# A change to a kernel

A Trainium2 kernel in raw Bass. Each change is traced through the code before it is run; then its result is given, and at the end why.

## The inputs

From the reference program:

~~~python
kernel_name = 'mk_seq_postln_d2_jaxref_r8_ea76f7'
~~~

The reference program's inputs, by name, type and shape:

~~~text
L0_attn_inputs: float32 [4, 512, 128]
L0_attn_ln_gamma: float32 [128]
L0_attn_ln_beta: float32 [128]
L0_attn_Wq: float32 [16, 16]
L0_attn_bq: float32 [16]
L0_attn_Wk: float32 [16, 16]
L0_attn_bk: float32 [16]
L0_attn_Wv: float32 [16, 16]
L0_attn_bv: float32 [16]
L0_attn_Wp: float32 [16, 16]
L0_attn_u_bias: float32 [8, 16]
L0_attn_v_bias: float32 [8, 16]
L0_attn_Wo: float32 [128, 128]
L0_attn_bo: float32 [128]
L0_ffn_rms_w: float32 [128]
L0_ffn_gate_w: float32 [8, 128]
L0_ffn_W1: float32 [8, 128, 512]
L0_ffn_b1: float32 [8, 512]
L0_ffn_W2: float32 [8, 512, 128]
L0_ffn_b2: float32 [8, 128]
L1_attn_W_in: float32 [128, 512]
L1_attn_b_in: float32 [512]
L1_attn_conv_w: float32 [256, 1, 3]
L1_attn_conv_b: float32 [256]
L1_attn_Wa: float32 [256, 256]
L1_attn_ba: float32 [256]
L1_attn_Wb: float32 [256, 256]
L1_attn_bb: float32 [256]
L1_attn_Wc: float32 [256, 256]
L1_attn_bc: float32 [256]
L1_attn_Wo: float32 [256, 128]
L1_attn_bo: float32 [128]
L1_attn_gamma: float32 [128]
L1_attn_beta: float32 [128]
L1_ffn_router_w: float32 [128, 14]
L1_ffn_w1: float32 [14, 128, 256]
L1_ffn_b1: float32 [14, 256]
L1_ffn_w2: float32 [14, 256, 128]
L1_ffn_b2: float32 [14, 128]
~~~

## The kernel

This version passes the check below. Parts that the changes do not touch are left out, as marked.

~~~python
from contextlib import ExitStack
import numpy as np
import concourse.bass as bass
from concourse import mybir
from concourse.alu_op_type import AluOpType as ALU
F32 = mybir.dt.float32
I32 = mybir.dt.int32
U32 = mybir.dt.uint32
ACT = mybir.ActivationFunctionType
AX = mybir.AxisListType
P = 128
B, S, D = 4, 512, 128
TB = S // P
NTOK = B * TB
H, DH = 8, 16
HG = 4
NG = H // HG
SCALE = float(D) ** -0.5
E0, F0 = 8, 512
E1, F1 = 14, 256
INNER = 256
NC = INNER // P
RING = 3
def slot_tiles(experts):
    most = (B * S + experts * (P - 1)) // P
    return -(-most // RING) * RING
NT0, NT1 = slot_tiles(E0), slot_tiles(E1)
WW0 = F0 + F0 + F0 // P + D
WW1 = F1 + F1 + F1 // P + D
def columns(fields):
    at, out = 0, {}
    for name, width in fields:
        out[name] = (at, width)
        at += width
    return out, at
FIELDS_A = [("ident", P), ("tri", P), ("wq", P), ("wk0", P), ("wk1", P), ("wv", P), ("m1_0", P), ("m1_1", P),
            ("m2_0", P), ("m2_1", P), ("wp", P), ("pem", H), ("gamma", 1), ("beta", 1), ("bq", 1), ("v", 1), ("pmask", 2),
            ("bk0", 1), ("bk1", 1), ("u0", 1), ("u1", 1), ("v0", 1), ("v1", 1), ("bv", D), ("bo", D), ("wo", D)]
FIELDS_T = [("cos0", S), ("cos1", S), ("sin0", S), ("sin1", S), ("ka0", S), ("ka1", S), ("kb0", S), ("kb1", S)]
FIELDS_B = [("upper", P), ("ones", P), ("rms", D), ("gate", E0), ("router", E1), ("bo1", D),
            ("rev0", NTOK * E0), ("rev1", NTOK * E1), ("run0", NTOK * E0), ("run1", NTOK * E1),
# ... lines 42 to 45 left out
COL_A, WIDE_A = columns(FIELDS_A)
COL_T, WIDE_T = columns(FIELDS_T)
COL_B, WIDE_B = columns(FIELDS_B)
def plan_attention():
    jobs, plan = [], []
    def job(name, *where):
        jobs.append((name, *where))
        plan.append(("job", len(jobs) - 1))
    def projections(b):
        return [("stats", b), ("normz", b), ("job", "zT", b), ("job", "q", b), ("job", "k", b, 0), ("job", "k", b, 1),
                ("job", "v", b), ("job", "t1", b, 0), ("job", "t2", b, 0), ("job", "t1", b, 1),
                ("job", "t2", b, 1), ("job", "corr", b)]
    def put(event):
        if event[0] == "job":
            job(*event[1:])
        else:
            plan.append(event)
# ... lines 63 to 65 left out
    units = B * TB * H
    waiting = {}
    per = TB * H
    for b in range(1, B):
        for n, e in enumerate(projections(b)):
            waiting.setdefault((b - 1) * per + 2 * n + (2 if n == 0 else 6), []).append(e)
    for n in range(NTOK):
        at = H * (n + 1)
        waiting.setdefault(at + 1, []).append(("norm", n))
        waiting.setdefault(at + 2, []).append(("job", "ctxT", n))
        waiting.setdefault(at + 4, []).append(("job", "out", n))
        if n % TB == TB - 1:
            b = n // TB
            waiting.setdefault(at + 5, []).append(("post", b))
            waiting.setdefault(at + 8, []).append(("post2", b))
            waiting.setdefault(at + 11, []).append(("rms", b))
            waiting.setdefault(at + 12, []).append(("job", "xT", b))
            waiting.setdefault(at + 14, []).append(("job", "logits", b))
    plan.append(("score", 0))
    plan.append(("score", 1))
    for u in range(units + 16):
        if u < units:
            plan.append(("probs", u))
        if u + 2 < units:
            plan.append(("score", u + 2))
        for e in waiting.pop(u, []):
            put(e)
        if 1 <= u <= units:
            plan.append(("values", u - 1))
    assert not waiting, waiting
    return jobs, plan
def plan_recurrence():
    steps = [("P", 0)]
    for b in range(B):
        if b + 1 < B:
            steps.append(("P", b + 1))
        steps.append(("G", b))
        steps.append(("O", b))
    return steps
def build(nc, x_in, ca_in, ct_in, cb_in, wp0_in, wp1_in, out):
    jobs, plan = plan_attention()
    number = {j: k for k, j in enumerate(jobs)}
    power = {e: k + 1 for k, e in enumerate(e for e in plan if e[0] in ("stats", "post", "rms"))}
    variance = {e: k + 1 for k, e in enumerate(e for e in plan if e[0] in ("stats", "post"))}
    xs = [nc.dram_tensor(f"slots_in_{l}", (n * P, D), F32, kind="Internal").ap() for l, n in ((0, NT0), (1, NT1))]
    ys = [nc.dram_tensor(f"slots_out_{l}", (n * P, D), F32, kind="Internal").ap() for l, n in ((0, NT0), (1, NT1))]
    x_view = x_in.rearrange("b (t p) d -> p (b t) d", p=P)
    out_view = out.rearrange("b (t p) d -> p (b t) d", p=P)
    with ExitStack() as ctx:
        def sb(name, shape, dt=F32):
            return ctx.enter_context(nc.sbuf_tensor(name, shape, dt))
        def sem(name):
            return ctx.enter_context(nc.semaphore(name))
        bank = [ctx.enter_context(nc.psum_tensor(f"bank{i}", [P, 512], F32)) for i in range(8)]
        ca = sb("ca", [P, WIDE_A])
        cb = sb("cb", [P, WIDE_B])
        def A(name, rows=slice(None)):
            at, w = COL_A[name]
            return ca[rows, at:at + w]
        def C(name, a=0, n=None, rows=slice(None)):
            at, w = COL_B[name]
            return cb[rows, at + a:at + a + (w - a if n is None else n)]
        QW = S + 1
# ... lines 129 to 131 left out
        def part(at, w):
            return rest[:, at:at + 2 * NG * w].rearrange("p (r g q) -> p r g q", r=2, g=NG)
        qa = part(0, QW)
        qb = part(2 * NG * QW, S)
        ka = part(2 * NG * (QW + S), S)
        kb = part(2 * NG * (QW + 2 * S), S)
        wp1 = arena1[:, 0:E1 * WW1]
        def T(name):
            at, w = COL_T[name]
            return ct[:, at:at + w]
        PJ = S + 2
        REC = NC * (2 * PJ + 5 * S * 2 + 2 * S)
        arena2 = sb("arena2", [P, max(E0 * WW0, REC)])
        wp0 = arena2[:, 0:E0 * WW0]
        xa = sb("xa", [P, NTOK, D])
        xb = sb("xb", [P, NTOK, D])
        xc = sb("xc", [P, NTOK, D])
        z = sb("z", [P, TB, D])
        xnT = sb("xnT", [P, S])
        qvT = sb("qvT", [P, 2, QW])
        vv = sb("vv", [P, 2, TB, D])
        corr = sb("corr", [P, 2, TB, H])
        t1 = sb("t1", [P, S])
        t2 = sb("t2", [P, S])
        work = sb("work", [P, 4 * S])
        prob = work[:, 0:2 * S].rearrange("p (r k) -> p r k", r=2)
        probT = work[:, 2 * S:4 * S].rearrange("p (r k) -> p r k", r=2)
        hT = work[:, 0:RING * F0].rearrange("p (r f) -> p r f", r=RING)
        yb = work[:, RING * F0:RING * (F0 + D)].rearrange("p (r d) -> p r d", r=RING)
        cn = sb("cn", [P, D])
        cT = sb("cT", [P, P])
        col = sb("col", [P, 8])
        pm1 = sb("pm1", [P, H])
        nmax = sb("nmax", [P, 2, 1])
        rsum = sb("rsum", [P, 2, H])
        rinv = sb("rinv", [P, H])
        st = sb("st", [P, TB, 6])
        mv = sb("mv", [P, 2, TB, 2])
        rstd = sb("rstd", [P, 3, TB])
# ... lines 171 to 175 left out
        zeros = sb("zeros", [P, 512])
# ... lines 177 to 186 left out
        def rec(*dims):
            n = int(np.prod(dims))
            v = arena2[:, rec_at[0]:rec_at[0] + n]
            rec_at[0] += n
            names = "abc"[:len(dims)]
            return v.rearrange(f"p ({' '.join(names)}) -> p {' '.join(names)}", **{k: d for k, d in zip(names, dims)})
# ... lines 193 to 215 left out
        s_v = sem("s_v")
# ... lines 217 to 219 left out
        s_exp = sem("s_exp")
        s_pT = sem("s_pT")
        s_pTs = sem("s_pTs")
        s_pv = sem("s_pv")
        s_job = sem("s_job")
        s_out = sem("s_out")
        s_q = sem("s_q")
        s_norm = sem("s_norm")
        s_var = sem("s_var")
        s_sq = sem("s_sq")
        s_rt = sem("s_rt")
# ... lines 231 to 263 left out
        s_lg3 = sem("s_lg3")
        s_fin = sem("s_fin")
        s_store = sem("s_store")
        MISC = [bank[6], bank[7]]
        SB_ = [bank[0], bank[1]]
        DA, PT = bank[2], bank[3]
        CTX = [bank[4], bank[5]]
        def uof(u):
            n, h = divmod(u, H)
            b, i = divmod(n, TB)
            g, j = divmod(h, HG)
            return b, i, h, g, j, n
        def bq_ready(b, g):
            return 2 * (NG * b + g) + 2
# ... lines 278 to 292 left out
                def load(m, r):
                    eng.wait_ge(s_xT[l], m - RING + 1)
                    eng.dma_start(xt[:, r, :], xs[l][bass.ds(m * P, P), :]).then_inc(s_xload[l][r], 16)
                def store(m, r):
                    eng.wait_ge(s_yb[l], m + 1)
                    eng.dma_start(ys[l][bass.ds(m * P, P), :], yb[:, r, :]).then_inc(s_ystore[l][r], 16)
# ... lines 299 to 329 left out
            def rsqrt(var, dst, width, scale, eps, need):
                eng.wait_ge(*need)
                if steps[0]:
                    eng.wait_ge(s_gstep, steps[0])
                eng.tensor_scalar(dst, var, scale, eps, ALU.mult, ALU.add).then_inc(s_gstep, 1)
                steps[0] += 1
                eng.wait_ge(s_gstep, steps[0])
                eng.tensor_tensor(dst, dst, half[:, 0:width], ALU.pow).then_inc(s_pow, 1)
# ... lines 338 to 350 left out
            def move(l, rows_from, ready):
                eng.wait_ge(s_zs, 16 * ((NT0 + NT1) // 3))
                eng.wait_ge(*ready)
                for t in range(NTOK):
                    eng.indirect_dma_start(xs[l][:, :], bass.IndirectOffsetOnAxis(ap=pos[:, t:t + 1], axis=0),
                                           rows_from[:, t, :], None).then_inc(s_disp[l], 16)
                for r in range(RING):
                    eng.wait_ge(s_ystore[l][r], 16 * ((NT0, NT1)[l] // RING))
                for t in range(NTOK):
                    eng.indirect_dma_start(xa[:, t, :], None, ys[l][:, :],
                                           bass.IndirectOffsetOnAxis(ap=pos[:, t:t + 1], axis=0))\
                       .then_inc(s_gath[l][t // TB], 16)
# ... lines 363 to 393 left out
        def _(eng):
            for kind, *w in plan:
                if kind == "score":
                    u = w[0]
                    b, i, h, g, j, n = uof(u)
                    eng.wait_ge(s_fixed, u + 1)
                    if u >= 2:
                        eng.wait_ge(s_pT, u - 1)
                    if h == 0 and n >= 2:
                        eng.wait_ge(s_norm, n - 1)
                    eng.activation(prob[:, u % 2, :], SB_[u % 2][:, :], ACT.Exp, bias=nmax[:, u % 2, :],
                                   accum_out=rsum[:, n % 2, h:h + 1]).then_inc(s_exp, 1)
                elif kind == "probs":
                    u = w[0]
                    eng.wait_ge(s_pT, u + 1)
                    if u >= 2:
                        eng.wait_ge(s_pv, u - 1)
                    eng.activation(probT[:, u % 2, :], PT[:, :], ACT.Copy).then_inc(s_pTs, 1)
                elif kind == "rms":
                    b = w[0]
# ... lines 414 to 419 left out
            def router_exp(l, E, need):
                eng.wait_ge(s_rt, need)
                eng.activation(rt[1][:, 0:NTOK * E], rt[0][:, 0:NTOK * E], ACT.Exp).then_inc(s_rte, 1)
            def experts(l, nt, F, func):
                CH = F // P
                def tile(m, r, first):
                    eng.wait_ge(s_h[l], m + 1)
                    if not first:
                        eng.wait_ge(s_y[l], m - (RING - 1))
                    for c in range(CH):
                        eng.activation(hT[:, r, c * P:(c + 1) * P], bank[r][:, c * P:(c + 1) * P], func,
                                       bias=wbuf[:, r, 2 * F + c:2 * F + c + 1]).then_inc(s_act[l], 1)
# ... lines 432 to 438 left out
            for kind, b in plan_recurrence():
# ... lines 440 to 452 left out
                elif kind == "G":
                    for c in range(NC):
                        for q, (dst, f, bias) in enumerate(((ga, ACT.Sigmoid, "ba"), (gb, ACT.Sigmoid, "bb"),
# ... lines 456 to 464 left out
                            eng.activation(dst[:, r, c, :], bank[4 + (3 * (NC * b + c) + q) % 2][:, :], f,
                                           bias=C(bias, c, 1)).then_inc(s_ract, 1)
            router_exp(1, E1, 5)
            experts(1, NT1, F1, ACT.Gelu)
        @block.tensor
        def _(eng):
            ident = A("ident")
            eng.wait_ge(s_ca, 16)
            for kind, *w in plan:
                if kind == "score":
                    u = w[0]
                    b, i, h, g, j, n = uof(u)
                    rows = slice(32 * j, 32 * j + 32)
                    if u >= 2:
                        eng.wait_ge(s_exp, u - 1)
                    if u >= 1:
                        eng.wait_ge(s_diag, u)
                    if i == 0 and j == 0:
                        eng.wait_ge(s_q, bq_ready(b, g))
                    lhs = slice(i * P, (i + 1) * P)
                    r = b % 2
                    if i:
                        eng.matmul(SB_[u % 2][:, 0:i * P], qa[rows, r, g, lhs], ka[rows, r, g, 0:i * P],
                                   start=True, stop=True)
                    eng.matmul(SB_[u % 2][:, i * P:S], qb[rows, r, g, lhs], kb[rows, r, g, i * P:S],
                               start=True, stop=True)
                    eng.matmul(DA[:, 0:P], qa[rows, r, g, lhs], ka[rows, r, g, i * P:(i + 1) * P],
                               start=True, stop=True).then_inc(s_score, 1)
                elif kind == "probs":
                    u = w[0]
                    eng.wait_ge(s_exp, u + 1)
                    if u >= 1:
                        eng.wait_ge(s_pTs, u)
                    for t in range(TB):
                        mm = eng.transpose(PT[:, t * P:(t + 1) * P], prob[:, u % 2, t * P:(t + 1) * P], ident)
                    mm.then_inc(s_pT, 1)
                elif kind == "values":
                    u = w[0]
                    b, i, h, g, j, n = uof(u)
                    eng.wait_ge(s_pTs, u + 1)
                    if h == 0 and n >= 2:
                        eng.wait_ge(s_norm, n - 1)
                    for t in range(TB):
                        mm = eng.matmul(CTX[n % 2][:, h * DH:(h + 1) * DH], probT[:, u % 2, t * P:(t + 1) * P],
                                        vv[:, b % 2, t, h * DH:(h + 1) * DH], start=(t == 0), stop=(t == TB - 1))
                    mm.then_inc(s_pv, 1)
                elif kind == "job":
                    k = w[0]
                    name, *a = jobs[k]
                    bk = MISC[k % 2]
                    if k >= 2:
                        eng.wait_ge(s_out, k - 1)
                    def after(*other):
                        eng.wait_ge(s_out, number[other] + 1)
                    if name == "pem":
                        mm = eng.matmul(bk[:, 0:H], A("wp"), A("pem"), start=True, stop=True)
# ... lines 521 to 529 left out
                        mm = eng.matmul(bk[:, :], A(f"wk{a[1]}"), xnT[:, :], start=True, stop=True)
                    elif name == "v":
                        after("zT", a[0])
                        for t in range(TB):
                            mm = eng.matmul(bk[:, t * P:(t + 1) * P], xnT[:, t * P:(t + 1) * P], A("wv"),
                                            start=True, stop=True)
                    elif name in ("t1", "t2"):
                        after("q", a[0])
# ... lines 538 to 542 left out
                        for t in range(TB):
                            mm = eng.matmul(bk[:, t * H:(t + 1) * H], qvT[:, a[0] % 2, t * P + 1:(t + 1) * P + 1],
                                            pm1[:, :], start=True, stop=True)
                    elif name == "ctxT":
                        eng.wait_ge(s_norm, a[0] + 1)
                        mm = eng.transpose(bk[:, 0:P], cn[:, :], ident)
                    elif name == "out":
                        after("ctxT", a[0])
                        mm = eng.matmul(bk[:, 0:D], cT[:, :], A("wo"), start=True, stop=True)
                    elif name == "xT":
                        eng.wait_ge(s_xn2, TB * (a[0] + 1))
                        for t in range(TB):
                            mm = eng.transpose(bk[:, t * P:(t + 1) * P], xc[:, a[0] * TB + t, :], ident)
                    elif name == "logits":
                        after("xT", a[0])
                        eng.wait_ge(s_cb, 16)
                        for t in range(TB):
                            mm = eng.matmul(bk[:, t * E0:(t + 1) * E0], xnT2[:, t * P:(t + 1) * P], C("gate"),
                                            start=True, stop=True)
                    mm.then_inc(s_job, 1)
            def counts(l, E):
                eng.wait_ge(s_rt, 4 * l + 2)
                eng.matmul(bank[0][:, 0:NTOK * E], C("upper"), rt[2][:, 0:NTOK * E], start=True, stop=True)\
                   .then_inc(s_rtp, 1)
                eng.matmul(bank[1][:, 0:NTOK * E], C("ones"), rt[2][:, 0:NTOK * E], start=True, stop=True)\
                   .then_inc(s_rtp, 1)
            def experts(l, nt, F):
                CH = F // P
                def transpose(m, r, it):
                    eng.wait_ge(s_xload[l][r], (it + 1) * 16)
                    if not (isinstance(m, int) and m == 0):
                        eng.wait_ge(s_xTs[l], m)
                    eng.transpose(bank[6][:, 0:P], xt[:, r, :], ident).then_inc(s_xT[l], 1)
                def hidden(m, r, first):
                    eng.wait_ge(s_xTs[l], m + 1)
                    eng.wait_ge(s_wb[l], m + 1)
                    if not first:
                        eng.wait_ge(s_act[l], (m - (RING - 1)) * CH)
                    for c in range(CH):
                        mm = eng.matmul(bank[r][:, c * P:(c + 1) * P], wbuf[:, r, c * P:(c + 1) * P], xTs[:, r, :],
                                        start=True, stop=True)
                    mm.then_inc(s_h[l], 1)
                def result(m, r, first):
                    eng.wait_ge(s_act[l], (m + 1) * CH)
                    if not first:
                        eng.wait_ge(s_yb[l], m - (RING - 1))
                    for c in range(CH):
                        mm = eng.matmul(bank[3 + r][:, 0:D], hT[:, r, c * P:(c + 1) * P],
                                        wbuf[:, r, F + c * D:F + (c + 1) * D], start=(c == 0), stop=(c == CH - 1))
                    mm.then_inc(s_y[l], 1)
# ... lines 593 to 662 left out
        def _(eng):
            last = [None]
            tally = {}
            def count(s):
                tally[s.name] = tally.get(s.name, 0) + 1
                last[0] = (s, tally[s.name])
                return s
            def own():
                eng.wait_ge(*last[0])
# ... lines 672 to 675 left out
            def stats(rows, half_, sem_out):
                own()
                for t in range(TB):
                    eng.bn_stats(st[:, t, :], rows(t)).then_inc(count(s_v), 1)
                own()
                for t in range(TB):
                    eng.bn_aggr(mv[:, half_, t, :], st[:, t, :]).then_inc(count(sem_out if t == TB - 1 else s_v), 1)
            def normed(dst, rows, k, sem_each):
                own()
                for t in range(TB):
                    eng.tensor_scalar(dst(t), rows(t), mv[:, k, t, 0:1], rstd[:, k, t:t + 1], ALU.subtract, ALU.mult)\
                       .then_inc(count(sem_each), 1)
            for kind, *w in plan:
# ... lines 689 to 693 left out
                elif kind == "normz":
                    b = w[0]
                    if b:
                        eng.wait_ge(s_job, number[("zT", b - 1)] + 1)
                    eng.wait_ge(s_pow, power[("stats", b)])
                    normed(lambda t: z[:, t, :], lambda t: xa[:, b * TB + t, :], 0, s_z)
                elif kind == "score":
                    u = w[0]
                    b, i, h, g, j, n = uof(u)
                    sc_b = SB_[u % 2]
                    eng.wait_ge(s_score, u + 1)
                    eng.copy_predicated(sc_b[:, i * P:(i + 1) * P], A("tri").bitcast(U32), DA[:, 0:P])\
                       .then_inc(count(s_diag), 1)
                    own()
                    wide = min(P, S - 1 - i * P)
                    eng.scalar_tensor_tensor(out=sc_b[:, i * P + 1:i * P + 1 + wide], in0=A("ident")[:, 0:wide],
                                             scalar=corr[:, b % 2, i, h:h + 1],
                                             in1=sc_b[:, i * P + 1:i * P + 1 + wide],
                                             op0=ALU.mult, op1=ALU.add).then_inc(count(s_v), 1)
                    own()
                    if u >= 2:
                        eng.wait_ge(s_exp, u - 1)
                    eng.tensor_reduce(nmax[:, u % 2, :], sc_b[:, :], AX.X, ALU.max, negate=True)\
                       .then_inc(count(s_fixed), 1)
                elif kind == "norm":
                    n = w[0]
                    eng.wait_ge(s_exp, H * (n + 1))
                    own()
                    eng.reciprocal(rinv[:, :], rsum[:, n % 2, :]).then_inc(count(s_v), 1)
                    own()
                    eng.wait_ge(s_pv, H * (n + 1))
                    if n:
                        eng.wait_ge(s_job, number[("ctxT", n - 1)] + 1)
                    eng.tensor_tensor(cn[:, :].rearrange("p (h d) -> p h d", h=H),
                                      CTX[n % 2][:, 0:D].rearrange("p (h d) -> p h d", h=H),
                                      rinv[:, :].unsqueeze(2).broadcast_to([P, H, DH]), ALU.mult)\
                       .then_inc(count(s_norm), 1)
                elif kind == "post":
                    b = w[0]
# ... lines 733 to 737 left out
                elif kind == "job":
                    k = w[0]
                    name, *a = jobs[k]
                    bk = MISC[k % 2]
                    if name == "xT":
                        b = a[0]
                        eng.wait_ge(s_cb, 16)
                        eng.wait_ge(s_pow, power[("rms", b)])
                        for t in range(TB):
                            eng.scalar_tensor_tensor(out=xc[:, b * TB + t, :], in0=xb[:, b * TB + t, :],
                                                     scalar=rstd[:, 2, t:t + 1], in1=C("rms"),
                                                     op0=ALU.mult, op1=ALU.mult).then_inc(count(s_xn2), 1)
                    own()
                    eng.wait_ge(s_job, k + 1)
                    if name == "pem":
                        eng.tensor_copy(pm1[:, :], bk[:, 0:H]).then_inc(count(s_out), 1)
                    elif name == "zT":
                        if a[0]:
                            eng.wait_ge(s_job, number[("v", a[0] - 1)] + 1)
                        eng.tensor_scalar(xnT[:, :], bk[:, :], A("gamma"), A("beta"), ALU.mult, ALU.add)\
                           .then_inc(count(s_out), 1)
                    elif name == "q":
                        eng.tensor_scalar(qvT[:, a[0] % 2, 0:S], bk[:, :], col[:, 0:1], None, ALU.add)\
                           .then_inc(count(s_out), 1)
                    elif name == "k":
                        b, g = a
# ... lines 764 to 766 left out
                        eng.scalar_tensor_tensor(out=ka[:, b % 2, g, :], in0=bk[:, :], scalar=A(f"bk{g}"),
                                                 in1=T(f"ka{g}"), op0=ALU.add, op1=ALU.add).then_inc(count(s_v), 1)
                        eng.scalar_tensor_tensor(out=kb[:, b % 2, g, :], in0=bk[:, :], scalar=A(f"bk{g}"),
                                                 in1=T(f"kb{g}"), op0=ALU.add, op1=ALU.add).then_inc(count(s_out), 1)
                    elif name == "v":
                        if a[0] >= 2:
                            eng.wait_ge(s_pv, (a[0] - 1) * TB * H)
                        eng.tensor_tensor(vv[:, a[0] % 2, :, :], bk[:, :].rearrange("p (t d) -> p t d", t=TB),
                                          A("bv").unsqueeze(1).broadcast_to([P, TB, D]), ALU.add)\
                           .then_inc(count(s_out), 1)
                    elif name == "t1":
                        eng.scalar_tensor_tensor(out=t1[:, :], in0=bk[:, :], scalar=col[:, 1 + a[1]:2 + a[1]],
                                                 in1=T(f"cos{a[1]}"), op0=ALU.add, op1=ALU.mult)\
                           .then_inc(count(s_out), 1)
                    elif name == "t2":
                        b, g = a
                        r = b % 2
                        eng.tensor_tensor(t2[:, :], bk[:, :], T(f"sin{g}"), ALU.mult).then_inc(count(s_out), 1)
                        own()
                        if b >= 2:
                            eng.wait_ge(s_score, (b - 1) * TB * H)
                        eng.wait_ge(s_set, 4)
                        eng.tensor_tensor(qa[:, r, g, 0:S], t1[:, :], t2[:, :], ALU.add).then_inc(count(s_q), 1)
                        own()
                        eng.tensor_scalar(t2[:, :], qa[:, r, g, 1:S + 1], A("pmask")[:, 0:1], None, ALU.mult)\
                           .then_inc(count(s_v), 1)
                        own()
                        eng.scalar_tensor_tensor(out=qb[:, r, g, :], in0=qa[:, r, g, 0:S], scalar=A("pmask")[:, 1:2],
                                                 in1=t2[:, :], op0=ALU.mult, op1=ALU.add).then_inc(count(s_q), 1)
                    elif name == "corr":
                        eng.tensor_copy(corr[:, a[0] % 2, :, :].rearrange("p t h -> p (t h)"), bk[:, 0:TB * H])\
                           .then_inc(count(s_out), 1)
                    elif name == "ctxT":
                        eng.tensor_copy(cT[:, :], bk[:, 0:P]).then_inc(count(s_out), 1)
                    elif name == "out":
                        eng.wait_ge(s_xbo, a[0] // TB + 1)
                        eng.tensor_tensor(xb[:, a[0], :], bk[:, 0:D], xb[:, a[0], :], ALU.add)\
                           .then_inc(count(s_out), 1)
                    elif name == "xT":
                        if a[0]:
                            eng.wait_ge(s_job, number[("logits", a[0] - 1)] + 1)
                        eng.tensor_copy(xnT2[:, :], bk[:, :]).then_inc(count(s_out), 1)
                    elif name == "logits":
                        b = a[0]
                        eng.tensor_copy(lg[:, b * TB * E0:(b + 1) * TB * E0], bk[:, 0:TB * E0])\
                           .then_inc(count(s_out), 1)
            def route(l, E, nt, width, logits):
                N = NTOK * E
                def ie(v):
                    return v[:, 0:N].rearrange("p (i e) -> p i e", e=E)
                def ei(v):
                    return v[:, 0:N].rearrange("p (e i) -> p i e", e=E)
                def over_e(v):
                    return v.unsqueeze(2).broadcast_to([P, NTOK, E])
# ... lines 821 to 858 left out
                M = nt * E
# ... lines 860 to 883 left out
                def fetch(m, r, first):
                    off = eng.value_load(offs[0:1, bass.ds(m, 1)], min_val=0, max_val=((E0, E1)[l] - 1) * width)
                    if not first:
                        eng.wait_ge(s_y[l], m - (RING - 1))
                        eng.wait_ge(s_yb[l], m - (RING - 1))
                    eng.tensor_copy(wbuf[:, r, 0:width], wp[:, bass.ds(off, width)]).then_inc(s_wb[l], 1)
                def turned(m, r, first):
                    eng.wait_ge(s_xT[l], m + 1)
                    if not first:
                        eng.wait_ge(s_h[l], m - (RING - 1))
                    eng.tensor_copy(xTs[:, r, :], bank[6][:, 0:P]).then_inc(s_xTs[l], 1)
                def result(m, r, turn, first):
                    eng.wait_ge(s_y[l], m + 1)
                    if not first:
                        eng.wait_ge(s_ystore[l][r], turn * 16)
                    eng.wait_ge(s_wb[l], m + 1)
                    eng.tensor_tensor(yb[:, r, :], bank[3 + r][:, 0:D], wbuf[:, r, 2 * F + F // P:width], ALU.add)\
                       .then_inc(s_yb[l], 1)
# ... lines 902 to 915 left out
            def after_experts(l, b, dst, sem_each):
                eng.wait_ge(s_gath[l][b], 16 * TB)
                base = (xb, xb)[l]
                own()
                for t in range(b * TB, (b + 1) * TB):
                    eng.scalar_tensor_tensor(out=dst[:, t, :], in0=xa[:, t, :], scalar=sm[:, 4, t:t + 1],
                                             in1=base[:, t, :], op0=ALU.mult, op1=ALU.add).then_inc(count(s_v), 1)
                stats(lambda t: dst[:, b * TB + t, :], 1, s_var)
                nvar[0] += 1
                npow[0] += 1
                eng.wait_ge(s_pow, npow[0])
                normed(lambda t: dst[:, b * TB + t, :], lambda t: dst[:, b * TB + t, :], 1, sem_each)
# ... lines 928 to 1011 left out
def kernel(**inputs):
# ... lines 1013 to 1018 left out
    k = np.arange(S, dtype=np.float64)
    def diagonal(w, transposed=False):
        m = np.zeros((P, P), f32)
        for h in range(H):
            m[h * DH:(h + 1) * DH, h * DH:(h + 1) * DH] = w.T if transposed else w
        return m
    def column(v):
        return np.reshape(v, (-1, 1))
    def across(v):
        return np.broadcast_to(np.reshape(v, (1, -1)), (P, v.size))
    fa = {"ident": eye, "tri": np.tril(np.ones((P, P), f32)), "wq": diagonal(a["L0_attn_Wq"]),
          "wv": diagonal(a["L0_attn_Wv"]), "wp": diagonal(a["L0_attn_Wp"]),
          "gamma": column(a["L0_attn_ln_gamma"]), "beta": column(a["L0_attn_ln_beta"]),
          "bq": column(np.tile(a["L0_attn_bq"], H)), "v": column(a["L0_attn_v_bias"]),
          "bv": across(np.tile(a["L0_attn_bv"], H)), "bo": across(a["L0_attn_bo"]), "wo": a["L0_attn_Wo"]}
    ft = {}
    pem, pmask = np.zeros((P, H), f32), np.zeros((P, 2), f32)
    for h in range(H):
# ... lines 1037 to 1042 left out
        cos, sin, ka, kb = np.full((P, S), SCALE, f32), np.zeros((P, S), f32), np.zeros((P, S), f32), np.zeros((P, S), f32)
# ... lines 1044 to 1067 left out
    def chunks(w, n):
        return w.reshape(n, P, -1).transpose(1, 0, 2).reshape(P, -1)
# ... lines 1070 to 1077 left out
    for l, (E, nt) in enumerate(((E0, NT0), (E1, NT1))):
        fb[f"rev{l}"] = across(np.tile(np.arange(E, 0, -1), NTOK))
        fb[f"run{l}"] = across(np.tile(np.arange(NTOK) > 0, E))
        fb[f"thr{l}"] = across(np.tile(P * np.arange(NTOK), E))
        fb[f"slot{l}"] = across(np.repeat(np.arange(nt), E))
    def packed(fields, values):
        return np.concatenate([np.asarray(values[n], f32).reshape(P, w) for n, w in fields], axis=1)
    def experts(w1, b1, w2, b2):
        E, _, F = w1.shape
        return np.concatenate([w1.transpose(1, 0, 2), w2.reshape(E, F // P, P, D).transpose(2, 0, 1, 3).reshape(P, E, -1),
                               b1.reshape(E, F // P, P).transpose(2, 0, 1), np.broadcast_to(b2[None], (P, E, D))],
                              axis=2).reshape(P, -1)
# ... lines 1090 to 1094 left out
    args = [nc.dram_tensor(n + "_in", v.shape, F32, kind="ExternalInput").ap() for n, v in arrays.items()]
    args.append(nc.dram_tensor("out", (B, S, D), F32, kind="ExternalOutput").ap())
# ... lines 1097 to 1100 left out
~~~

## The check

Each version is built for the chip and then run in the instruction-level simulator with its race detector on. The run must end, and the outputs must be finite and agree with the reference within bounds. A version can fail by a data race, a semaphore race, a deadlock, NaN or inf, wrong values, a read of memory that it has not written, or a refusal by the build. The simulator fills memory that was never written with NaN and refuses most reads of bytes that still belong to an earlier tile.

## Change 1, to the kernel above

~~~diff
--- before.py
+++ after.py
@@ -21,6 +21,8 @@
 INNER = 256
 NC = INNER // P
 RING = 3
+AHEAD = 3
+HP = 32
 def slot_tiles(experts):
     most = (B * S + experts * (P - 1)) // P
     return -(-most // RING) * RING
@@ -33,9 +35,10 @@
         out[name] = (at, width)
         at += width
     return out, at
-FIELDS_A = [("ident", P), ("tri", P), ("wq", P), ("wk0", P), ("wk1", P), ("wv", P), ("m1_0", P), ("m1_1", P),
+FIELDS_A = [("ident", P), ("tri", P), ("wq", P), ("wk0", P), ("wk1", P), ("wv", 2 * P), ("m1_0", P), ("m1_1", P),
             ("m2_0", P), ("m2_1", P), ("wp", P), ("pem", H), ("gamma", 1), ("beta", 1), ("bq", 1), ("v", 1), ("pmask", 2),
-            ("bk0", 1), ("bk1", 1), ("u0", 1), ("u1", 1), ("v0", 1), ("v1", 1), ("bv", D), ("bo", D), ("wo", D)]
+            ("bk0", 1), ("bk1", 1), ("u0", 1), ("u1", 1), ("v0", 1), ("v1", 1), ("bv", 2 * D), ("bo", D),
+            ("wo0", D), ("wo1", D)]
 FIELDS_T = [("cos0", S), ("cos1", S), ("sin0", S), ("sin1", S), ("ka0", S), ("ka1", S), ("kb0", S), ("kb1", S)]
 FIELDS_B = [("upper", P), ("ones", P), ("rms", D), ("gate", E0), ("router", E1), ("bo1", D),
             ("rev0", NTOK * E0), ("rev1", NTOK * E1), ("run0", NTOK * E0), ("run1", NTOK * E1),
@@ -53,7 +56,7 @@
         plan.append(("job", len(jobs) - 1))
     def projections(b):
         return [("stats", b), ("normz", b), ("job", "zT", b), ("job", "q", b), ("job", "k", b, 0), ("job", "k", b, 1),
-                ("job", "v", b), ("job", "t1", b, 0), ("job", "t2", b, 0), ("job", "t1", b, 1),
+                ("job", "v", b, 0), ("job", "v", b, 1), ("job", "t1", b, 0), ("job", "t2", b, 0), ("job", "t1", b, 1),
                 ("job", "t2", b, 1), ("job", "corr", b)]
     def put(event):
         if event[0] == "job":
@@ -68,12 +71,13 @@
     per = TB * H
     for b in range(1, B):
         for n, e in enumerate(projections(b)):
-            waiting.setdefault((b - 1) * per + 2 * n + (2 if n == 0 else 6), []).append(e)
+            waiting.setdefault((b - 1) * per + 2 * n + (2 if n == 0 else 4), []).append(e)
     for n in range(NTOK):
         at = H * (n + 1)
-        waiting.setdefault(at + 1, []).append(("norm", n))
-        waiting.setdefault(at + 2, []).append(("job", "ctxT", n))
-        waiting.setdefault(at + 4, []).append(("job", "out", n))
+        waiting.setdefault(at, []).append(("recip", n))
+        waiting.setdefault(at + 1, []).append(("job", "rT", n))
+        waiting.setdefault(at + 2, []).append(("norm", n))
+        waiting.setdefault(at + 3, []).append(("job", "out", n))
         if n % TB == TB - 1:
             b = n // TB
             waiting.setdefault(at + 5, []).append(("post", b))
@@ -81,13 +85,13 @@
             waiting.setdefault(at + 11, []).append(("rms", b))
             waiting.setdefault(at + 12, []).append(("job", "xT", b))
             waiting.setdefault(at + 14, []).append(("job", "logits", b))
-    plan.append(("score", 0))
-    plan.append(("score", 1))
+    for u in range(AHEAD):
+        plan.append(("score", u))
     for u in range(units + 16):
         if u < units:
             plan.append(("probs", u))
-        if u + 2 < units:
-            plan.append(("score", u + 2))
+        if u + AHEAD < units:
+            plan.append(("score", u + AHEAD))
         for e in waiting.pop(u, []):
             put(e)
         if 1 <= u <= units:
@@ -143,28 +147,30 @@
         REC = NC * (2 * PJ + 5 * S * 2 + 2 * S)
         arena2 = sb("arena2", [P, max(E0 * WW0, REC)])
         wp0 = arena2[:, 0:E0 * WW0]
+        att = arena2[:, E0 * WW0:REC]
         xa = sb("xa", [P, NTOK, D])
         xb = sb("xb", [P, NTOK, D])
         xc = sb("xc", [P, NTOK, D])
         z = sb("z", [P, TB, D])
         xnT = sb("xnT", [P, S])
         qvT = sb("qvT", [P, 2, QW])
-        vv = sb("vv", [P, 2, TB, D])
+        vv = att[:, 0:2 * TB * H * HP].rearrange("p (r t d) -> p r t d", r=2, t=TB)
+        beside = 2 * TB * H * HP
         corr = sb("corr", [P, 2, TB, H])
         t1 = sb("t1", [P, S])
         t2 = sb("t2", [P, S])
-        work = sb("work", [P, 4 * S])
-        prob = work[:, 0:2 * S].rearrange("p (r k) -> p r k", r=2)
-        probT = work[:, 2 * S:4 * S].rearrange("p (r k) -> p r k", r=2)
+        work = sb("work", [P, (AHEAD + 2) * S])
+        prob = work[:, 0:AHEAD * S].rearrange("p (r k) -> p r k", r=AHEAD)
+        probT = work[:, AHEAD * S:(AHEAD + 2) * S].rearrange("p (r k) -> p r k", r=2)
         hT = work[:, 0:RING * F0].rearrange("p (r f) -> p r f", r=RING)
         yb = work[:, RING * F0:RING * (F0 + D)].rearrange("p (r d) -> p r d", r=RING)
-        cn = sb("cn", [P, D])
-        cT = sb("cT", [P, P])
+        cx = att[:, beside:beside + NG * P]
+        rT = att[:, beside + NG * P:beside + 2 * NG * P]
+        rinv = att[:, beside + 2 * NG * P:beside + 3 * NG * P]
         col = sb("col", [P, 8])
         pm1 = sb("pm1", [P, H])
-        nmax = sb("nmax", [P, 2, 1])
+        nmax = sb("nmax", [P, AHEAD, 1])
         rsum = sb("rsum", [P, 2, H])
-        rinv = sb("rinv", [P, H])
         st = sb("st", [P, TB, 6])
         mv = sb("mv", [P, 2, TB, 2])
         rstd = sb("rstd", [P, 3, TB])
@@ -224,6 +230,7 @@
         s_job = sem("s_job")
         s_out = sem("s_out")
         s_q = sem("s_q")
+        s_rinv = sem("s_rinv")
         s_norm = sem("s_norm")
         s_var = sem("s_var")
         s_sq = sem("s_sq")
@@ -264,10 +271,10 @@
         s_lg3 = sem("s_lg3")
         s_fin = sem("s_fin")
         s_store = sem("s_store")
-        MISC = [bank[6], bank[7]]
-        SB_ = [bank[0], bank[1]]
-        DA, PT = bank[2], bank[3]
-        CTX = [bank[4], bank[5]]
+        SCORE = bank[0:AHEAD]
+        DA, PT = bank[3], bank[4]
+        CTX = bank[5:7]
+        JOB = bank[7]
         def uof(u):
             n, h = divmod(u, H)
             b, i = divmod(n, TB)
@@ -397,11 +404,11 @@
                     u = w[0]
                     b, i, h, g, j, n = uof(u)
                     eng.wait_ge(s_fixed, u + 1)
-                    if u >= 2:
-                        eng.wait_ge(s_pT, u - 1)
+                    if u >= AHEAD:
+                        eng.wait_ge(s_pT, u - AHEAD + 1)
                     if h == 0 and n >= 2:
                         eng.wait_ge(s_norm, n - 1)
-                    eng.activation(prob[:, u % 2, :], SB_[u % 2][:, :], ACT.Exp, bias=nmax[:, u % 2, :],
+                    eng.activation(prob[:, u % AHEAD, :], SCORE[u % AHEAD][:, :], ACT.Exp, bias=nmax[:, u % AHEAD, :],
                                    accum_out=rsum[:, n % 2, h:h + 1]).then_inc(s_exp, 1)
                 elif kind == "probs":
                     u = w[0]
@@ -475,8 +482,8 @@
                     u = w[0]
                     b, i, h, g, j, n = uof(u)
                     rows = slice(32 * j, 32 * j + 32)
-                    if u >= 2:
-                        eng.wait_ge(s_exp, u - 1)
+                    if u >= AHEAD:
+                        eng.wait_ge(s_exp, u - AHEAD + 1)
                     if u >= 1:
                         eng.wait_ge(s_diag, u)
                     if i == 0 and j == 0:
@@ -484,9 +491,9 @@
                     lhs = slice(i * P, (i + 1) * P)
                     r = b % 2
                     if i:
-                        eng.matmul(SB_[u % 2][:, 0:i * P], qa[rows, r, g, lhs], ka[rows, r, g, 0:i * P],
+                        eng.matmul(SCORE[u % AHEAD][:, 0:i * P], qa[rows, r, g, lhs], ka[rows, r, g, 0:i * P],
                                    start=True, stop=True)
-                    eng.matmul(SB_[u % 2][:, i * P:S], qb[rows, r, g, lhs], kb[rows, r, g, i * P:S],
+                    eng.matmul(SCORE[u % AHEAD][:, i * P:S], qb[rows, r, g, lhs], kb[rows, r, g, i * P:S],
                                start=True, stop=True)
                     eng.matmul(DA[:, 0:P], qa[rows, r, g, lhs], ka[rows, r, g, i * P:(i + 1) * P],
                                start=True, stop=True).then_inc(s_score, 1)
@@ -496,7 +503,7 @@
                     if u >= 1:
                         eng.wait_ge(s_pTs, u)
                     for t in range(TB):
-                        mm = eng.transpose(PT[:, t * P:(t + 1) * P], prob[:, u % 2, t * P:(t + 1) * P], ident)
+                        mm = eng.transpose(PT[:, t * P:(t + 1) * P], prob[:, u % AHEAD, t * P:(t + 1) * P], ident)
                     mm.then_inc(s_pT, 1)
                 elif kind == "values":
                     u = w[0]
@@ -505,15 +512,16 @@
                     if h == 0 and n >= 2:
                         eng.wait_ge(s_norm, n - 1)
                     for t in range(TB):
-                        mm = eng.matmul(CTX[n % 2][:, h * DH:(h + 1) * DH], probT[:, u % 2, t * P:(t + 1) * P],
-                                        vv[:, b % 2, t, h * DH:(h + 1) * DH], start=(t == 0), stop=(t == TB - 1))
+                        mm = eng.matmul(CTX[n % 2][32 * j:32 * j + HP, g * P:(g + 1) * P],
+                                        vv[:, b % 2, t, h * HP:(h + 1) * HP], probT[:, u % 2, t * P:(t + 1) * P],
+                                        start=(t == 0), stop=(t == TB - 1))
                     mm.then_inc(s_pv, 1)
                 elif kind == "job":
                     k = w[0]
                     name, *a = jobs[k]
-                    bk = MISC[k % 2]
-                    if k >= 2:
-                        eng.wait_ge(s_out, k - 1)
+                    bk = JOB
+                    if k:
+                        eng.wait_ge(s_out, k)
                     def after(*other):
                         eng.wait_ge(s_out, number[other] + 1)
                     if name == "pem":
@@ -530,8 +538,9 @@
                         mm = eng.matmul(bk[:, :], A(f"wk{a[1]}"), xnT[:, :], start=True, stop=True)
                     elif name == "v":
                         after("zT", a[0])
-                        for t in range(TB):
-                            mm = eng.matmul(bk[:, t * P:(t + 1) * P], xnT[:, t * P:(t + 1) * P], A("wv"),
+                        for t in range(2):
+                            at = (2 * a[1] + t) * P
+                            mm = eng.matmul(bk[:, t * H * HP:(t + 1) * H * HP], xnT[:, at:at + P], A("wv"),
                                             start=True, stop=True)
                     elif name in ("t1", "t2"):
                         after("q", a[0])
@@ -543,12 +552,15 @@
                         for t in range(TB):
                             mm = eng.matmul(bk[:, t * H:(t + 1) * H], qvT[:, a[0] % 2, t * P + 1:(t + 1) * P + 1],
                                             pm1[:, :], start=True, stop=True)
-                    elif name == "ctxT":
+                    elif name == "rT":
+                        eng.wait_ge(s_rinv, a[0] + 1)
+                        for g in range(NG):
+                            mm = eng.transpose(bk[:, g * P:(g + 1) * P], rinv[:, g * P:(g + 1) * P], ident)
+                    elif name == "out":
                         eng.wait_ge(s_norm, a[0] + 1)
-                        mm = eng.transpose(bk[:, 0:P], cn[:, :], ident)
-                    elif name == "out":
-                        after("ctxT", a[0])
-                        mm = eng.matmul(bk[:, 0:D], cT[:, :], A("wo"), start=True, stop=True)
+                        for g in range(NG):
+                            mm = eng.matmul(bk[:, 0:D], cx[:, g * P:(g + 1) * P], A(f"wo{g}"),
+                                            start=(g == 0), stop=(g == NG - 1))
                     elif name == "xT":
                         eng.wait_ge(s_xn2, TB * (a[0] + 1))
                         for t in range(TB):
@@ -700,7 +712,7 @@
                 elif kind == "score":
                     u = w[0]
                     b, i, h, g, j, n = uof(u)
-                    sc_b = SB_[u % 2]
+                    sc_b = SCORE[u % AHEAD]
                     eng.wait_ge(s_score, u + 1)
                     eng.copy_predicated(sc_b[:, i * P:(i + 1) * P], A("tri").bitcast(U32), DA[:, 0:P])\
                        .then_inc(count(s_diag), 1)
@@ -711,22 +723,25 @@
                                              in1=sc_b[:, i * P + 1:i * P + 1 + wide],
                                              op0=ALU.mult, op1=ALU.add).then_inc(count(s_v), 1)
                     own()
-                    if u >= 2:
-                        eng.wait_ge(s_exp, u - 1)
-                    eng.tensor_reduce(nmax[:, u % 2, :], sc_b[:, :], AX.X, ALU.max, negate=True)\
+                    if u >= AHEAD:
+                        eng.wait_ge(s_exp, u - AHEAD + 1)
+                    eng.tensor_reduce(nmax[:, u % AHEAD, :], sc_b[:, :], AX.X, ALU.max, negate=True)\
                        .then_inc(count(s_fixed), 1)
+                elif kind == "recip":
+                    n = w[0]
+                    eng.wait_ge(s_exp, H * (n + 1))
+                    if n:
+                        eng.wait_ge(s_job, number[("rT", n - 1)] + 1)
+                    own()
+                    eng.reciprocal(rinv[:, :].rearrange("p (h d) -> p h d", h=H),
+                                   rsum[:, n % 2, :].unsqueeze(2).broadcast_to([P, H, HP])).then_inc(count(s_rinv), 1)
                 elif kind == "norm":
                     n = w[0]
-                    eng.wait_ge(s_exp, H * (n + 1))
-                    own()
-                    eng.reciprocal(rinv[:, :], rsum[:, n % 2, :]).then_inc(count(s_v), 1)
                     own()
                     eng.wait_ge(s_pv, H * (n + 1))
                     if n:
-                        eng.wait_ge(s_job, number[("ctxT", n - 1)] + 1)
-                    eng.tensor_tensor(cn[:, :].rearrange("p (h d) -> p h d", h=H),
-                                      CTX[n % 2][:, 0:D].rearrange("p (h d) -> p h d", h=H),
-                                      rinv[:, :].unsqueeze(2).broadcast_to([P, H, DH]), ALU.mult)\
+                        eng.wait_ge(s_job, number[("out", n - 1)] + 1)
+                    eng.tensor_tensor(cx[:, :], CTX[n % 2][:, 0:NG * P], rT[:, :], ALU.mult)\
                        .then_inc(count(s_norm), 1)
                 elif kind == "post":
                     b = w[0]
@@ -738,7 +753,7 @@
                 elif kind == "job":
                     k = w[0]
                     name, *a = jobs[k]
-                    bk = MISC[k % 2]
+                    bk = JOB
                     if name == "xT":
                         b = a[0]
                         eng.wait_ge(s_cb, 16)
@@ -753,7 +768,7 @@
                         eng.tensor_copy(pm1[:, :], bk[:, 0:H]).then_inc(count(s_out), 1)
                     elif name == "zT":
                         if a[0]:
-                            eng.wait_ge(s_job, number[("v", a[0] - 1)] + 1)
+                            eng.wait_ge(s_job, number[("v", a[0] - 1, 1)] + 1)
                         eng.tensor_scalar(xnT[:, :], bk[:, :], A("gamma"), A("beta"), ALU.mult, ALU.add)\
                            .then_inc(count(s_out), 1)
                     elif name == "q":
@@ -771,8 +786,9 @@
                     elif name == "v":
                         if a[0] >= 2:
                             eng.wait_ge(s_pv, (a[0] - 1) * TB * H)
-                        eng.tensor_tensor(vv[:, a[0] % 2, :, :], bk[:, :].rearrange("p (t d) -> p t d", t=TB),
-                                          A("bv").unsqueeze(1).broadcast_to([P, TB, D]), ALU.add)\
+                        eng.tensor_tensor(vv[:, a[0] % 2, 2 * a[1]:2 * a[1] + 2, :],
+                                          bk[:, :].rearrange("p (t d) -> p t d", t=2),
+                                          A("bv").unsqueeze(1).broadcast_to([P, 2, H * HP]), ALU.add)\
                            .then_inc(count(s_out), 1)
                     elif name == "t1":
                         eng.scalar_tensor_tensor(out=t1[:, :], in0=bk[:, :], scalar=col[:, 1 + a[1]:2 + a[1]],
@@ -796,8 +812,8 @@
                     elif name == "corr":
                         eng.tensor_copy(corr[:, a[0] % 2, :, :].rearrange("p t h -> p (t h)"), bk[:, 0:TB * H])\
                            .then_inc(count(s_out), 1)
-                    elif name == "ctxT":
-                        eng.tensor_copy(cT[:, :], bk[:, 0:P]).then_inc(count(s_out), 1)
+                    elif name == "rT":
+                        eng.tensor_copy(rT[:, :], bk[:, 0:NG * P]).then_inc(count(s_out), 1)
                     elif name == "out":
                         eng.wait_ge(s_xbo, a[0] // TB + 1)
                         eng.tensor_tensor(xb[:, a[0], :], bk[:, 0:D], xb[:, a[0], :], ALU.add)\
@@ -1027,10 +1043,17 @@
     def across(v):
         return np.broadcast_to(np.reshape(v, (1, -1)), (P, v.size))
     fa = {"ident": eye, "tri": np.tril(np.ones((P, P), f32)), "wq": diagonal(a["L0_attn_Wq"]),
-          "wv": diagonal(a["L0_attn_Wv"]), "wp": diagonal(a["L0_attn_Wp"]),
+          "wp": diagonal(a["L0_attn_Wp"]),
           "gamma": column(a["L0_attn_ln_gamma"]), "beta": column(a["L0_attn_ln_beta"]),
           "bq": column(np.tile(a["L0_attn_bq"], H)), "v": column(a["L0_attn_v_bias"]),
-          "bv": across(np.tile(a["L0_attn_bv"], H)), "bo": across(a["L0_attn_bo"]), "wo": a["L0_attn_Wo"]}
+          "bo": across(a["L0_attn_bo"])}
+    wv, bv, wo = np.zeros((P, H, HP), f32), np.zeros((H, HP), f32), np.zeros((H, HP, D), f32)
+    for h in range(H):
+        wv[h * DH:(h + 1) * DH, h, 0:DH] = a["L0_attn_Wv"]
+        bv[h, 0:DH] = a["L0_attn_bv"]
+        wo[h, 0:DH] = a["L0_attn_Wo"][h * DH:(h + 1) * DH]
+    wo = wo.reshape(NG, P, D)
+    fa |= {"wv": wv, "bv": across(bv), "wo0": wo[0], "wo1": wo[1]}
     ft = {}
     pem, pmask = np.zeros((P, H), f32), np.zeros((P, 2), f32)
     for h in range(H):
~~~

### Trace

1. The hunks in order.
 - Constants: `AHEAD = 3` and `HP = 32` are added.
 - `FIELDS_A`: `wv` and `bv` go to 256 columns; `wo` becomes `wo0` and `wo1`.
 - Plan: `v` becomes two jobs; projection steps use offset 4; `recip`, `rT`, `norm`, `out` sit at `at`, +1, +2, +3; scores run three ahead.
 - SBUF: `att` is the tail of `arena2` and holds `vv`, `cx`, `rT`, `rinv`. `work` is five rows of S; `nmax` has three slots; `cn`, `cT` are gone.
 - Semaphore `s_rinv` is added. Banks: SCORE 0-2, DA 3, PT 4, CTX 5-6, JOB 7.
 - ACT, PE and DVE: ring modulus 3, transposed context product, one job bank, new `rT` job and `recip` event.
 - Host: padded `wv`, `bv`, `wo`.

2. Does the tail of `arena2` hold everything? WW0 = 512+512+4+128 = 1156, so `E0 * WW0` = 9248. REC = 2*(2*514 + 5120 + 1024) = 14344. The tail has 5096 columns. `vv` takes 2*4*8*32 = 2048, and with NG = 2 the other three take 256 each, which ends at 2816. `max(E0 * WW0, REC)` was already 14344, so the arena does not grow. Elsewhere `work` gains 512 and `ca` 384 columns, while 1024+128+128+8 leave as separate tensors; SBUF use falls.

3. Who else writes those tail bytes? `wp0` stops at 9248, so the weight load misses them. The `rec` views share them, and the recurrence comes after layer 0's experts, which depend on the last logits. The lines placing and first writing the `rec` views are left out; no printed line writes the tail early.

4. `work` aliases: `hT` spans 0..1536, exactly `prob`; `yb` spans 1536..1920, within `probT` slot 0. The size 2560 covers both. Expert writes follow `s_h` and `s_y`, after PE has issued and finished the attention reads that the routing depends on.

5. Score ring. For u = 3 PE waits `s_exp` >= 1, so exp 0 has left bank 0; for u = 127 it waits 125, exp of 124, and both are slot 1. DVE's maximum into `nmax[:, u % AHEAD, :]` uses the same count. ACT's exp 3 waits `s_pT` >= 1, transposes of unit 0, before reusing `prob` slot 0. `DA` is one bank, and `s_diag` >= u releases it from unit u-1. Scores 0 to 2 need no release, since the slots are fresh.

6. Can three ahead make a cycle? At step u, PE issues probs u (needs exp u), then score u+3 (needs exp u). ACT's exp u was planned at step u-3 and needs only probs u-3. ACT's probs u needs values u-2, planned at step u-1. At a tile's first head, exp 8n is planned at step 8n-3 and needs `s_norm` >= n-1; norm n-2 is planned at 8(n-1)+2 = 8n-6, earlier on DVE. That norm needs values 8n-9, planned at 8n-8, before it on PE. No wait points forward.

7. Batch change. Projections now number 13, so `corr` is n = 12 at offset 28 and the last `t2` is n = 11 at offset 26. Score 32b is planned at offset 29, so `s_q` and `corr` are ready. `normz` moves to offset 6; its pow was requested by `stats` at offset 2, before `post` at 5, and `power` is counted from the plan itself. `z` is still guarded by the previous `zT`.

8. One job bank: is anything overwritten before evacuation? Job k on PE waits `s_out` >= k, meaning jobs 0..k-1 evacuated. In the printed job branches each job raises `s_out` once, on its last read of the bank: `v` halves once each, `rT` once, `t2` at its only bank read, `k` on its second read. The first read in `k` increments `s_v` and precedes on a queue the Trainium skill calls strict FIFO, with the later op's increment releasing PE. For the last job, logits 3, the same holds. DVE's wait for job k follows PE's job k in the same plan order, so no cycle arises; xT's `s_xn2` is produced inside the same DVE event before its `s_job` wait.

9. `v` halves. Half a[1] computes two 256-column outputs, 512 fp32, one bank. Tokens start at (2*a[1]+t)*128: 0, 128, then 256, 384. DVE writes slots 2*a[1] and 2*a[1]+1 of `vv`. `zT` now waits for `("v", b-1, 1)`, the last reader of `xnT` among the two halves, with q and k earlier. Overwriting batch 0's half at a[0] = 2 needs `s_pv` >= 32, values 31 at step 32, while the job is at step 48.

10. Context product. Stationary is `vv` [128, 32], moving is `probT` [128, 128]; the output is [32, 128] at partitions 32*j, columns g*128. Partition starts 0, 32, 64, 96 are legal column tiles by the Trainium skill's tensor-engine page. Does `start` damage another group? The PSUM page says it clears bits over the bank and written quadrants, not data. Head 4 clears head 0's bits in quadrant 0 after head 0's four matmuls have finished their accumulation, so its data stays. All eight heads fill 128 partitions and 256 columns, so `norm` reads nothing unwritten.

11. Does the normaliser line up? `rinv` column h*32+d at query q transposes, per g, to row 32j+d, column g*128+q, which is CTX's layout. `rsum` is read through a zero-step broadcast, an input. `norm` has only one PSUM input and writes SBUF. `wo` reshapes from (8, 32, D) to (2, 128, D), the same row order. Padding rows of `wv`, `bv`, `wo` are zero, so rows d >= 16 contribute zero. `wv` packs as 256 columns and `across(bv)` as 256.

12. New handoffs. `recip` n waits all exps of tile n and the previous `rT` transposes, then raises `s_rinv`; PE waits it. `rT` is copied after `s_job`, and `norm` begins with `own()`, so the copy is finished. `rT` n overwrites after `norm` n-1: PE's out n-1 waited on `s_norm`, and DVE waited on its `s_job`. `cx` is protected by out n-1. `rsum` reuse waits `s_norm` >= n-1, and that norm follows its recip through PE's `rT`. CTX reuse carries the same count. For n = 15, recip is at step 128, rT 129, norm 130, out 131, and logits 142, inside the loop's 144.

13. No fault survives on the printed lines. The riskiest access is the placement of `vv`, `cx`, `rT` and `rinv` beyond `wp0`, closed by the 9248 boundary; next is the single job bank, closed by `eng.wait_ge(s_out, k)`. What remains is the unseen `rec` initialisation. The forecast is a pass.

Verdict before the run: it passes the check (chance of passing: 86 in 100).

### Result

The version passed the check.

## Why change 1 passed

A near version read memory that it had not written, or went out of bounds:

~~~text
RuntimeError: Attempt to read data for sbuf tensor corr (id: 16) accessed memory that's uninitialized
~~~

From that version to this one:

~~~diff
--- before.py
+++ after.py
@@ -72,5 +72,5 @@
     for b in range(1, B):
         for n, e in enumerate(projections(b)):
-            waiting.setdefault((b - 1) * per + 2 * n + (2 if n == 0 else 6), []).append(e)
+            waiting.setdefault((b - 1) * per + 2 * n + (2 if n == 0 else 4), []).append(e)
     for n in range(NTOK):
         at = H * (n + 1)
~~~

The fragile place is `corr` at a batch boundary. DVE reads it as `scalar=corr[:, b % 2, i, h:h+1]` in each `score`, and no semaphore in that branch waits for the `corr` job. Only the plan order, which is DVE's program order, puts the write first, followed by `own()`.

The change uses up slack twice. Splitting `v` makes `corr` entry 12 of `projections` instead of 11, and `AHEAD = 3` plans the score of unit 32 at step 29 instead of 30. With `2 * n + (2 if n == 0 else 4)` the `corr` job falls at step 24 + 4 = 28, one step before that score.

With 6 it falls at step 30. Score 32 then reads slot 1 of `corr` before anything has written it, which is the near version's message, "sbuf tensor corr ... uninitialized". The message names only the tensor, so unit 32 as the first reader is likely rather than shown. The last `t2` job would be at step 28, still early enough for `s_q`. In the kernel before the change, `corr` stood at 22 + 6 = 28 and score 32 at 30. The deciding rule comes from the code: a read that only plan order puts behind its write needs that write earlier in the plan.

The trace in hindsight. The forecast was right. Step 7 decided it: `corr` at offset 28 against score `32b` at offset 29. It did not say that no semaphore wait names the `corr` job, so that only this one step of plan order puts the write ahead of the read and of the `own()` that covers it, and step 13 ranked the tail of `arena2` and the job bank as the riskiest instead. One statement is false: step 6, "needs only probs u-3"; exp u also waits `eng.wait_ge(s_fixed, u + 1)`. The waits still close no cycle. Step 3 rested on left-out lines for the `rec` views; the pass settles that doubt for the simulator only. The chip was not run.

To carry over. When a change adds an entry to a planned sequence or issues scores further ahead, recompute the step of each last producer against its first reader, above all for data like `corr` whose write only plan order puts ahead of its reader.
